# A change to a kernel

A Trainium2 kernel in raw Bass. Each change is traced through the code before it is run; then its result is given, and at the end why.

## The inputs

From the reference program:

~~~python
kernel_name = 'mk_gnn_preln_d1_gnn_r8_ce48a6'
_drawn_inputs = setup_inputs
def setup_inputs(seed: int=0):
    np.random.seed(seed)
    _w = jnp.asarray
    def _rec_inputs():
        import jax
        import jax.numpy as jnp
        _gk = jax.random.key(seed)
        x = -0.000202 + 1 * jax.random.normal(jax.random.fold_in(_gk, 1), (12500, 128), jnp.float32)
        src = jax.random.randint(jax.random.fold_in(_gk, 2), (400000,), 0, 12500, jnp.int32)
        dst = jax.random.randint(jax.random.fold_in(_gk, 3), (400000,), 0, 12500, jnp.int32)
        _o = jnp.argsort(dst, stable=True)
        src = src[_o]
        dst = dst[_o]
        edge_attr_32 = 0.000196303 + 1.00016 * jax.random.normal(jax.random.fold_in(_gk, 11), (400000, 32), jnp.float32)
        return (x, src, dst, edge_attr_32)
    x, src, dst, edge_attr_32 = _rec_inputs()
    def _L0_gnn_setup():
        import jax, jax.numpy as jnp
        import numpy as np
        N, E = (6250, 100000)
        ND, ED, OD = (128, 32, 128)
        key = jax.random.key(seed)
        ks = jax.random.split(key, 12)
        inp = {'x': jax.random.normal(ks[0], (N, ND), dtype=jnp.float32), 'ei': jax.random.randint(ks[1], (2, E), 0, N, dtype=jnp.int64), 'ea': jax.random.normal(ks[2], (E, ED), dtype=jnp.float32), 'w1': jax.random.normal(ks[3], (2 * ND + ED, OD), dtype=jnp.float32) / np.sqrt(2 * ND + ED), 'b1': jnp.zeros((OD,), dtype=jnp.float32), 'w2': jax.random.normal(ks[4], (OD, OD), dtype=jnp.float32) / np.sqrt(OD), 'b2': jnp.zeros((OD,), dtype=jnp.float32), 'w_ih': jax.random.normal(ks[5], (OD, 3 * ND), dtype=jnp.float32) / np.sqrt(OD), 'b_ih': jnp.zeros((3 * ND,), dtype=jnp.float32), 'w_hh': jax.random.normal(ks[6], (ND, 3 * ND), dtype=jnp.float32) / np.sqrt(ND), 'b_hh': jnp.zeros((3 * ND,), dtype=jnp.float32)}
        return inp
    _L0_gnn_all = _L0_gnn_setup()
    _L0_gnn_in = {k: v for k, v in _L0_gnn_all.items() if k in ('w1', 'b1', 'w2', 'b2', 'w_ih', 'b_ih', 'w_hh', 'b_hh')}
    del _L0_gnn_all
    return {'x': x, 'src': src, 'dst': dst, 'edge_attr_32': edge_attr_32, 'L0_gnn_w1': _L0_gnn_in['w1'], 'L0_gnn_b1': _L0_gnn_in['b1'], 'L0_gnn_w2': _L0_gnn_in['w2'], 'L0_gnn_b2': _L0_gnn_in['b2'], 'L0_gnn_w_ih': _L0_gnn_in['w_ih'], 'L0_gnn_b_ih': _L0_gnn_in['b_ih'], 'L0_gnn_w_hh': _L0_gnn_in['w_hh'], 'L0_gnn_b_hh': _L0_gnn_in['b_hh']}
def setup_inputs(seed=0):
    import zlib
    import numpy as np
    out = dict(_drawn_inputs(seed))
    spreads = {'L0_gnn_b1': (0.0, 0.1),
     'L0_gnn_b2': (0.0, 0.1),
     'L0_gnn_b_ih': (0.0, 0.766),
     'L0_gnn_b_hh': (0.0, 0.8)}
    factors = {}
    for name, (base, spread) in spreads.items():
        noise = np.random.default_rng([zlib.crc32(name.encode()), seed]).standard_normal(out[name].shape)
        drawn = base * np.exp(spread * noise) if base else spread * noise
        out[name] = jnp.asarray(drawn.astype(out[name].dtype))
    for name, factor in factors.items():
        out[name] = (out[name] * factor).astype(out[name].dtype)
    return out
~~~

## The kernel

This version passes the check below. Parts that the changes do not touch are left out, as marked.

~~~python
from contextlib import ExitStack
import concourse.bass as bass
from concourse import mybir
ALU = mybir.AluOpType
ACT = mybir.ActivationFunctionType
AX = mybir.AxisListType
F32 = mybir.dt.float32
I32 = mybir.dt.int32
P = 128
EPS = 1e-05
N = 12500
NT = -(-N // P)
# ... lines 13 to 23 stand in the diff
G = 5
# ... lines 25 to 30 stand in the diff
WB = P - ED
W = WB - 1
BMAX = N - W
FN = N // CHUNKS
# ... lines 35 to 37 left out
SETS = ((0, 1, 2), (3, 4))
NSETS = len(SETS)
SET_OF = {s: k for k, members in enumerate(SETS) for s in members}
STARTS = {members[0]: k for k, members in enumerate(SETS)}
ENDS = {members[-1]: k for k, members in enumerate(SETS)}
ONEHOT_PLACE = (0, 1, 2, 0, 1)
# ... lines 44 to 53 stand in the diff
GATES = 3 * D
ROW = D + 4
def gather_tiles(s):
    return T - 1 if s == PICKED else T
def gnn_kernel(nc, x, src_cols, dst_cols, dst_rows, src_tiles, dst_tiles, ea_t, w1, b1, w2, b2, w_ih, b_ih, w_hh, b_hh, out):
    p_rows = nc.dram_tensor("p_rows", [NPAD, D], F32, kind="Internal").ap()
    base_f_dram = nc.dram_tensor("base_f_dram", [CHUNKS, NSETS], F32, kind="Internal").ap()
    base_i_dram = nc.dram_tensor("base_i_dram", [CHUNKS, NSETS], I32, kind="Internal").ap()
    q_rows = nc.dram_tensor("q_rows", [NPAD, D], F32, kind="Internal").ap()
    sum_rows = nc.dram_tensor("sum_rows", [NPAD, ROW], F32, kind="Internal").ap()
    with ExitStack() as ctx:
        def sb(name, shape, dt=F32):
            return ctx.enter_context(nc.sbuf_tensor(name, shape, dt))
        def sem(name):
            return ctx.enter_context(nc.semaphore(name))
        def sems(name, n):
            return [sem(f"{name}{i}") for i in range(n)]
# ... lines 71 to 76 stand in the diff
        stage = [low[:, k * SW:(k + 1) * SW].rearrange("p (n f) -> p n f", f=D) for k in range(2)]
        at = 2 * SW
        dst_nat = low[0:CHUNKS, at:at + G * GE].bitcast(I32)
        at += G * GE
        w1_src = low[:, at:at + D]
        at += D
        w2_sb = low[:, at:at + D]
        at += D
        w2T = low[:, at:at + D]
        at += D
        wih_sb = low[:, at:at + GATES]
# ... lines 88 to 100 stand in the diff
        onehot = sb("onehot", [P, 1 + max(ONEHOT_PLACE), T, WB])
        base_bc = sb("base_bc", [P, CHUNKS * NSETS])
        lhs = sb("lhs", [P, G, T, PGAP])
        dst_row = sb("dst_row", [WB, G, GE], I32)
# ... lines 105 to 108 left out
        w1_dst = sb("w1_dst", [P, D])
        w1_keep = sb("w1_keep", [P, D])
        picked = sb("picked", [P, P])
        idx = sb("idx", [P, G, T], I32)
        count = sb("count", [WB, G])
        set_count = sb("set_count", [WB, NSETS])
        ident = sb("ident", [P, P])
        iota_w = sb("iota_w", [P, W])
# ... lines 117 to 120 left out
        bih_col = sb("bih_col", [P, 3])
        bhh_col = sb("bhh_col", [P, 3])
        brz_col = sb("brz_col", [P, 2])
        eps_col = sb("eps_col", [P, 1])
        stats = sb("stats", [P, 2, NB, 6])
        mv = sb("mv", [P, 2, NB, 2])
# ... lines 127 to 133 stand in the diff
        base_f = sb("base_f", [P, NSETS])
        base_n = sb("base_n", [P, NSETS], I32)
        viol = sb("viol", [P, 4])
        floor_c = sb("floor_c", [P, 1])
        flag_f = sb("flag_f", [1, 1])
        flag_i = sb("flag_i", [1, 1], I32)
# ... lines 140 to 158 left out
        ps = ctx.enter_context(nc.psum_tensor("ps", [P, 4096], F32))
# ... lines 160 to 165 left out
        q_ps = ps[0:W, 0:D]
        iota_ps = ps[:, 512:512 + W]
        last_ps = [ps[:, b * 512:b * 512 + LN] for b in (0, 1, 2, 4)]
        last_back = ps[0:FN, 3584:3584 + LAG * D].rearrange("p (k f) -> p k f", k=LAG)
# ... lines 170 to 187 stand in the diff
        idx_in, ea_in, dst_row_in, rows_in = (sems(n, G) for n in ("idx_in", "ea_in", "dst_row_in", "rows_in"))
        onehot_ready, lhs_ready, pre_ready = (sems(n, G) for n in ("onehot_ready", "lhs_ready", "pre_ready"))
        summed, message_ready, seg_ready = (sems(n, G) for n in ("summed", "message_ready", "seg_ready"))
        h_win_ready, q_ready, rhs_ready, acc_added, counted = (sems(n, NSETS) for n in (
            "h_win_ready", "q_ready", "rhs_ready", "acc_added", "counted"))
# ... lines 193 to 203 stand in the diff
        block = ctx.enter_context(nc.Block())
        def wait(eng, s, value):
            if not (isinstance(value, int) and value <= 0):
                eng.wait_ge(s, value)
# ... lines 208 to 212 left out
        def exists(group):
            return group is not None and not (isinstance(group[0], int) and group[0] >= CHUNKS)
# ... lines 215 to 219 left out
        def over_chunks(eng, body, first=0):
# ... lines 221 to 232 left out
        def choose(eng, fast, general):
            eng.wait_ge(flag_ready, 1)
            misfit = eng.value_load(flag_i[0:1, 0:1], min_val=0, max_val=1)
            with eng.If(misfit == 0):
                fast()
            with eng.Else():
                general()
# ... lines 240 to 248 stand in the diff
            def load_next(i, par):
                sp.wait_ge(x_in[par], i * 16)
                load_x(i * 2 + par, par)
            load_x(0, 0)
            load_x(1, 1)
            sp.dma_start(w1_src, w1[0:D, :]).then_inc(w1_in, 16)
# ... lines 255 to 262 stand in the diff
                    load_next(i + LOADS_AHEAD, par)
                    store(i, par)
# ... lines 265 to 302 stand in the diff
            def load_group(c, s):
                wait(sp, lhs_ready[s], c)
                sp.dma_start(dst_row[:, s, :], dst_rows[bass.ds(c, 1), s * GE:(s + 1) * GE].to_broadcast([WB, GE])).then_inc(dst_row_in[s], 16)
                wait(sp, pre_ready[s], c)
                sp.dma_start(lhs[WB:P, s, :, 0:P],
                             ea_t[:, bass.ds(c * (G * GE) + s * GE, GE)].rearrange("f (t p) -> f t p", t=T)).then_inc(ea_in[s], 16)
            def chunk(c):
                for s in range(G):
                    ahead = after(c, s, AHEAD)
                    if exists(ahead):
# ... lines 313 to 335 stand in the diff
                    sp.wait_ge(rows_in[s], 16 * gather_tiles(s))
                sp.dma_start(g_b1, b1.unsqueeze(0)).then_inc(g_b1_in, 16)
                with sp.Fori(0, NT) as j:
                    sp.wait_ge(g_q_copied, j + 1)
                    sp.dma_start(q_rows[bass.ds(j * P, P), :], g_q).then_inc(g_q_stored, 16)
                with sp.Fori(0, TILES) as t:
                    sp.wait_ge(g_scattered, t * 16 + 16)
                    sp.dma_start(g_src, src_tiles[bass.ds(t, 1), :].rearrange("o p -> p o")).then_inc(g_src_in, 16)
                    sp.dma_start(g_dst, dst_tiles[bass.ds(t, 1), :].rearrange("o p -> p o")).then_inc(g_dst_in, 16)
                    sp.dma_start(lhs[WB:P, 0, 0, 0:P], ea_t[:, bass.ds(t * P, P)]).then_inc(g_ea_in, 16)
                sp.wait_ge(g_scattered, TILES * 16 + 16)
                def load_sums(j):
                    wait(sp, g_sumsT_ready, j)
                    sp.dma_start(g_sum, sum_rows[bass.ds(j * P, P), :]).then_inc(g_sums_in, 16)
                load_sums(0)
                with sp.Fori(1, NT) as j:
                    load_sums(j)
            choose(sp, fast, general)
# ... lines 354 to 361 stand in the diff
            pool.wait_ge(ident_zeroed, 1)
            nc.gpsimd.affine_select(out=ident[:], in_=ident[:], compare_op=ALU.not_equal, fill=1.0, base=0,
                                    pattern=[[-1, P]], channel_multiplier=1).then_inc(consts_ready, 1)
            def normalise(i, par, first):
                pool.wait_ge(shift_ready[par], i + 1)
                if not first:
                    pool.wait_ge(xT_ready[par], i)
                k = ACT_FROM - POOL_FROM
# ... lines 370 to 372 left out
                nc.gpsimd.tensor_tensor(y, xr, scale, ALU.mult).then_inc(scaled[par], 1)
                pool.wait_ge(scaled[par], i + 1)
                nc.gpsimd.tensor_tensor(y, y, offset, ALU.add).then_inc(xn_pool_ready[par], 1)
# ... lines 376 to 427 left out
        def _(act):
            act.dma_start(b2_col[:], b2.unsqueeze(1)).then_inc(bias_in, 16)
            act.dma_start(bih_col[:], b_ih).then_inc(bias_in, 16)
            act.dma_start(bhh_col[:], b_hh).then_inc(bias_in, 16)
# ... lines 432 to 436 left out
            def normalise(i, par, first):
                act.wait_ge(shift_ready[par], i + 1)
                if not first:
                    act.wait_ge(xT_ready[par], i)
                for t in range(ACT_FROM, NB):
                    last = nc.scalar.activation(xn[par][:, t * D:(t + 1) * D],
# ... lines 443 to 454 stand in the diff
                    act.wait_ge(p_stored[par], i * 16)
                nc.scalar.copy(stage[par].rearrange("p n f -> p (n f)"), p_ps[par]).then_inc(p_copied[par], 1)
# ... lines 457 to 502 stand in the diff
            def copy_window(c, k):
                b = nc.values_load(base_i[0:1, bass.ds(c * NSETS + k, 1)], (mybir.EngineType.Activation,), min_val=0, max_val=BMAX,
                                   skip_runtime_bounds_check_because=BASE_IN_RANGE)
# ... lines 506 to 508 left out
                nc.scalar.copy(h_win[:], hT[:, bass.ds(b, W)]).then_inc(h_win_ready[k], 1)
            def copy_q(c, k):
# ... lines 511 to 526 stand in the diff
                act.wait_ge(summed[s], c + 1)
                m = rows[:, s, 0:gather_tiles(s), :]
                nc.scalar.activation(m, m, ACT.Relu).then_inc(message_ready[s], 1)
                if s == PICKED:
                    nc.scalar.activation(rows[:, s, T - 1, :], pre_ps[s % 2][:, (T - 1) * D:GE], ACT.Relu).then_inc(message_ready[s], 1)
            def load_x_fin(n):
                wait(act, out_ready, n)
                act.dma_start(x_fin[:], x[bass.ds(n * FN, FN), :]).then_inc(x_fin_in, 16)
            def gate_activations(n):
                act.wait_ge(gates_ready, n + 1)
                wait(act, upd_ready, n)
                for g in range(2):
                    last = nc.scalar.activation(rz[:, g, :], gate_ps[:, g, :], ACT.Sigmoid, bias=brz_col[:, g:g + 1])
                last.then_inc(rz_ready, 1)
            def candidate(n):
                act.wait_ge(n_pre_ready, n + 1)
                nc.scalar.activation(cand[:], cand[:], ACT.Tanh, bias=bih_col[:, 2:3]).then_inc(cand_ready, 1)
            def store(n):
                act.wait_ge(out_ready, n + 1)
                act.dma_start(out[bass.ds(n * FN, FN), :], out_fin[:]).then_inc(stored, 16)
            def step(c, s):
# ... lines 548 to 551 left out
                if starting[1] in STARTS and exists(starting):
                    copy_window(starting[0], STARTS[starting[1]])
                if s == 0 and ending is not None:
                    load_x_fin(ending)
# ... lines 556 to 564 stand in the diff
                if s == 4 and ending is not None:
                    store(ending)
# ... lines 567 to 574 left out
            def finish_last():
                n = CHUNKS - LAG
                act.wait_ge(seg_ready[1], CHUNKS)
                act.dma_start(last_x, x[N - LN:N, :].rearrange("(k p) f -> p k f", p=FN)).then_inc(x_fin_in, 16)
# ... lines 579 to 597 left out
            def general():
# ... lines 599 to 609 left out
                with act.Fori(0, TILES) as t:
                    act.wait_ge(g_summed, t + 1)
                    nc.scalar.activation(g_p, g_p, ACT.Relu).then_inc(g_message_ready, 1)
                with act.Fori(0, NT) as j:
                    act.wait_ge(g_sumsT_ready, j + 1)
                    nc.scalar.copy(acc[:, bass.ds(j * P, P)], seg_ps[:, 0:P])
                    nc.scalar.copy(deg[0:1, bass.ds(j * P, P)], gate_ps1[0:1, 0:P]).then_inc(g_sumsT_kept, 1)
# ... lines 617 to 620 left out
        def _(dve):
            chain = [0]
            def link(ins):
                chain[0] += 1
# ... lines 625 to 630 stand in the diff
                if not first:
                    dve.reg_add(turn_reg, i, 1)
                    turn = turn_reg
                dve.wait_ge(x_in[par], i * 16 + 16)
                for t in range(NB):
                    last = nc.vector.bn_stats(stats[:, par, t, :], acc[:, bass.ds((i * 2 + par) * (NB * D) + t * D, D)])
                last.then_inc(stats_done[par], 1)
                dve.wait_ge(eps_set, 1)
                dve.wait_ge(stats_done[par], turn)
                for t in range(NB):
                    last = nc.vector.bn_aggr(mv[:, par, t, :], stats[:, par, t, :])
                last.then_inc(aggr_done[par], 1)
# ... lines 643 to 650 left out
            def normalise(i, par, first):
                if not first:
                    dve.wait_ge(xT_ready[par], i)
                for t in range(POOL_FROM):
                    last = nc.vector.tensor_scalar(xn[par][:, t * D:(t + 1) * D],
                                                   acc[:, bass.ds((i * 2 + par) * (NB * D) + t * D, D)],
                                                   mv[:, par, t, 0:1], rstd[:, par, t:t + 1], ALU.subtract, ALU.mult)
                last.then_inc(xn_dve_ready[par], 1)
# ... lines 659 to 666 left out
            with dve.Fori(1, BATCHES // 2 - 1) as i:
                statistics(i, 1, False)
                normalise(i, 0, False)
                scales(i, 1, False)
                statistics(i + 1, 0, False)
# ... lines 672 to 683 stand in the diff
                last = nc.vector.tensor_reduce(gmax[0:CHUNKS, k:k + 1], dn, AX.X, ALU.max)
            link(last)
            link(nc.vector.tensor_scalar(base_f[0:CHUNKS, :], gmin[0:CHUNKS, :], float(BMAX), None, ALU.min))
            nc.vector.tensor_copy(base_n[0:CHUNKS, :], base_f[0:CHUNKS, :]).then_inc(ranges_ready, 1)
            link(nc.vector.tensor_tensor(gmax[0:CHUNKS, :], gmax[0:CHUNKS, :], base_f[0:CHUNKS, :], ALU.subtract))
            nc.vector.tensor_reduce(viol[0:CHUNKS, 0:1], gmax[0:CHUNKS, :], AX.X, ALU.max)
            link(nc.vector.tensor_reduce(viol[0:CHUNKS, 1:2], gmin[0:CHUNKS, :], AX.X, ALU.min))
            nc.vector.tensor_scalar(viol[0:CHUNKS, 0:1], viol[0:CHUNKS, 0:1], float(W - 1), None, ALU.subtract)
# ... lines 692 to 708 stand in the diff
                dve.wait_ge(dst_in, c * 16 + 16)
                wait(dve, onehot_ready[G - 1], c)
                for k, members in enumerate(SETS):
                    tiles = slice(members[0] * T, (members[-1] + 1) * T)
                    last = nc.vector.tensor_scalar(dst_rel[:, tiles], dst_int[:, tiles], base_bc[:, bass.ds(c * NSETS + k, 1)], None,
                                                   ALU.subtract)
                last.then_inc(dst_rel_ready, 1)
            def build_onehot(c, s):
# ... lines 717 to 720 left out
                nc.vector.tensor_tensor(onehot[:, ONEHOT_PLACE[s], :, 0:W],
                                        dst_rel[:, s * T:(s + 1) * T].unsqueeze(2).to_broadcast([P, T, W]),
                                        iota_ps.unsqueeze(1).to_broadcast([P, T, W]), ALU.is_equal).then_inc(onehot_ready[s], 1)
            def build_lhs(c, s):
                dve.wait_ge(dst_row_in[s], c * 16 + 16)
                wait(dve, pre_ready[s], c)
                wait(dve, counted[SET_OF[s]], c)
# ... lines 728 to 730 left out
            def sum_counts(c, k):
                members = SETS[k]
                for s in members:
# ... lines 734 to 749 stand in the diff
                k = gather_tiles(s)
                dve.wait_ge(pre_ready[s], c + 1)
                dve.wait_ge(rows_in[s], c * (16 * k) + 16 * k)
                r = rows[:, s, 0:k, :].rearrange("p t f -> p (t f)")
                nc.vector.tensor_tensor(r, r, pre_ps[s % 2][:, 0:k * D], ALU.add).then_inc(summed[s], 1)
# ... lines 755 to 771 left out
            def update(n):
# ... lines 773 to 778 left out
                nc.vector.tensor_tensor(upd[:], upd[:], cand[:], ALU.add).then_inc(upd_ready, 1)
            def residual(n):
                dve.wait_ge(back_ready, n + 1)
                dve.wait_ge(x_fin_in, n * 16 + 16)
                wait(dve, stored, n * 16)
                nc.vector.tensor_tensor(out_fin[:], x_fin[:], back_ps, ALU.add).then_inc(out_ready, 1)
            def step(c, s):
                n, ending = finishing(c)
                done = before(c, s, AHEAD + 1)
                if done and done[1] in ENDS:
                    if isinstance(c, int) and c == 1:
# ... lines 790 to 795 stand in the diff
                    build_lhs(c, s)
                    if s in ENDS:
                        sum_counts(c, ENDS[s])
                if s != 1 and old:
# ... lines 800 to 806 stand in the diff
                if s == 1 and ending is not None:
                    candidate_pre(ending)
# ... lines 809 to 850 left out
            def general():
# ... lines 852 to 854 left out
                with dve.Fori(0, TILES) as t:
# ... lines 856 to 876 left out
                    assert step[0] == steps
                    nc.vector.tensor_tensor(g_p, g_p, g_q, ALU.add).then_inc(g_summed, 1)
                    nc.vector.tensor_tensor(g_new[:, D:D + 1], g_sum[:, D:D + 1], g_count, ALU.add)
# ... lines 880 to 888 stand in the diff
            pe.wait_ge(consts_ready, 1)
            pe.wait_ge(w1_in, 16)
            def transpose_rows(i, par, first):
                pe.wait_ge(xn_dve_ready[par], i + 1)
                pe.wait_ge(xn_pool_ready[par], i + 1)
                pe.wait_ge(xn_act_ready[par], i + 1)
                if not first:
                    pe.wait_ge(hT_kept[par], i)
                for t in range(NB):
# ... lines 898 to 908 stand in the diff
            transpose_rows(0, 1, True)
# ... lines 910 to 916 stand in the diff
                products(i, 1, False)
            i = BATCHES // 2 - 1
            transpose_rows(i, 1, False)
            products(i, 0, False)
            products(i, 1, False)
# ... lines 922 to 927 stand in the diff
            nc.tensor.matmul(setup_ps[:, 0:GATES], w2T, wih_sb, start=True, stop=True).then_inc(w2ih_ready, 1)
            pe.wait_ge(w2ih_copied, 1)
# ... lines 930 to 937 stand in the diff
                    pe.wait_ge(rhs_ready[old[1]], old[0] + 1)
                pe.wait_ge(h_win_ready[k], c + 1)
                nc.tensor.matmul(q_ps, h_win[:], w1_dst[:], start=True, stop=True).then_inc(q_ready[k], 1)
            def pre_activation(c, s):
                old = before(c, s, {0: 1, 1: 3}.get(s, 2))
                if old and old[1] == PICKED:
                    pe.wait_ge(message_ready[PICKED], old[0] * 2 + 2)
# ... lines 945 to 950 left out
                for t in range(T):
                    gathered = t < gather_tiles(s)
# ... lines 953 to 960 stand in the diff
                k = SET_OF[s]
                pe.wait_ge(onehot_ready[s], c + 1)
                pe.wait_ge(message_ready[s], c * 2 + 2 if s == PICKED else c + 1)
# ... lines 964 to 966 left out
                first, last = s in STARTS, s in ENDS
# ... lines 968 to 974 left out
            def gates(n):
# ... lines 976 to 978 left out
                for g in range(3):
                    cols = slice(g * D, (g + 1) * D)
                    nc.tensor.matmul(gate_ps[:, g, :], w2ih[:, cols], a, start=True, stop=False)
                    last = nc.tensor.matmul(gate_ps[:, g, :], b2ih[0:1, cols], d, start=False, stop=(g == 2))
# ... lines 983 to 1011 left out
            def fast():
# ... lines 1013 to 1030 left out
                for g in (2, 0, 1):
                    cols = slice(g * D, (g + 1) * D)
                    nc.tensor.matmul(last_ps[g], w2ih[:, cols], a, start=(g == 2), stop=False)
                    last = nc.tensor.matmul(last_ps[g], b2ih[0:1, cols], d, start=False, stop=True)
# ... lines 1035 to 1039 left out
                for k in range(LAG):
                    last = nc.tensor.transpose(last_back[:, k, :], last_upd[:, k * FN:(k + 1) * FN], ident[:])
                last.then_inc(back_ready, 1)
            def general():
# ... lines 1044 to 1069 left out
                pe.wait_ge(g_sumsT_kept, NT)
# ... lines 1071 to 1073 left out
def kernel(**inputs):
# ... lines 1075 to 1078 left out
    src = _np.asarray(inputs["src"])
    dst = _np.asarray(inputs["dst"])
    w = {k: _np.ascontiguousarray(inputs["L0_gnn_" + k]) for k in ("w1", "b1", "w2", "b2", "w_ih", "b_ih", "w_hh", "b_hh")}
# ... lines 1082 to 1088 stand in the diff
        "src_tiles": _np.ascontiguousarray(src.reshape(TILES, P)),
        "dst_tiles": _np.ascontiguousarray(dst.reshape(TILES, P)),
        "ea_t": _np.ascontiguousarray(_np.asarray(inputs["edge_attr_32"]).T),
# ... lines 1092 to 1104 left out
~~~

## The check

Each version is built for the chip and then run in the instruction-level simulator with its race detector on. The run must end, and the outputs must be finite and agree with the reference within bounds. A version can fail by a data race, a semaphore race, a deadlock, NaN or inf, wrong values, a read of memory that it has not written, or a refusal by the build. The simulator fills memory that was never written with NaN and refuses most reads of bytes that still belong to an earlier tile.

## Change 1, to the kernel above

~~~diff
--- before.py
+++ after.py
@@ -13,11 +13,9 @@
 NPAD = NT * P
 NB = 7
 LOADS_AHEAD = 4
-N_ZERO_DVE = N // 3
-POOL_FROM = 2
-ACT_FROM = 6
+POOL_FROM = 1
+ACT_FROM = 5
 BATCHES = NT // NB
-TAIL = N - (NT - 1) * P
 assert BATCHES % 2 == 0 and BATCHES * NB == NT
 E = 400000
 T = 5
@@ -25,6 +23,7 @@
 GE = T * P
 GROUPS = E // GE
 CHUNKS = GROUPS // G
+EVEN = CHUNKS // 16 * 16
 TILES = GROUPS * T
 assert CHUNKS * G * GE == E
 ED = 32
@@ -44,10 +43,10 @@
 AHEAD = 3
 PGAP = P + 4
 PICKED = 3
-PICKS_DVE = (8, 8, 8, 8, 0)
-PICKS_ACT = (24, 24, 24, 24, 0)
-N_DVE, N_ACT = sum(PICKS_DVE), sum(PICKS_ACT)
-assert N_DVE + N_ACT == P
+PICKS_DVE = ((0, 8), (32, 8), (64, 8), (96, 8))
+PICKS_ACT = ((8, 24), (40, 24), (72, 24), (104, 24))
+TURN_PICKS = tuple((d[0], d[1] + a[1]) for d, a in zip(PICKS_DVE, PICKS_ACT))
+assert sorted(e for first, n in PICKS_DVE + PICKS_ACT for e in range(first, first + n)) == list(range(P))
 IN_RANGE = "src holds node indices, 0 to N - 1"
 BASE_IN_RANGE = "the window's base is a least node index, and a minimum holds it at BMAX"
 D = 128
@@ -71,6 +70,7 @@
         acc = sb("acc", [P, NPAD])
         xt = acc[:, :].rearrange("p (n f) -> p n f", f=D)
         hT = sb("hT", [P, NPAD])
+        hT_nodes = hT[:, :].rearrange("f (p n) -> f n p", n=NT)
         low = sb("low", [P, NPAD])
         deg = low[0:1, :]
         SW = NB * D
@@ -88,13 +88,11 @@
         at += GATES
         xn = [low[:, at + k * NB * D:at + (k + 1) * NB * D] for k in range(2)]
         at += 2 * NB * D
-        hT_batch = [low[:, at + k * NB * D:at + (k + 1) * NB * D] for k in range(2)]
-        at += 2 * NB * D
         base_i = low[ED:ED + 1, at:at + CHUNKS * NSETS].bitcast(I32)
         at += CHUNKS * NSETS
         assert at <= NPAD
-        pick_dve = low[2 * ED:2 * ED + 1, 0:CHUNKS * N_DVE].bitcast(I32)
-        pick_act = low[3 * ED:3 * ED + 1, 0:CHUNKS * N_ACT].bitcast(I32)
+        picks = low[2 * ED:2 * ED + 1, NPAD - P:NPAD].bitcast(I32)
+        assert at <= NPAD - P
         dst_int = sb("dst_int", [P, G * T], I32)
         dst_rel = sb("dst_rel", [P, G * T])
         rows = sb("rows", [P, G, T, D])
@@ -127,7 +125,6 @@
         std = sb("std", [P, 2, NB])
         rstd = sb("rstd", [P, 2, NB])
         table_load = sb("table_load", [P, 1])
-        zero_col = sb("zero_col", [P, 1])
         shift = sb("shift", [P, 2, NB])
         gmin = sb("gmin", [P, NSETS])
         gmax = sb("gmax", [P, NSETS])
@@ -170,18 +167,17 @@
         xT_ps = [ps[:, k * 1024:k * 1024 + NB * D] for k in range(2)]
         p_ps = [ps[:, 2048 + k * 1024:2048 + k * 1024 + NB * D] for k in range(2)]
         setup_ps = ps[:, 0:512]
-        violT_ps = ps[0:1, 4096 - P:4096 - P + CHUNKS]
+        violT_ps = ps[0:1, 1536:1536 + CHUNKS]
         w1_in, weights_in, bias_in, dst_in, dstn_in = (sem(n) for n in ("w1_in", "weights_in", "bias_in", "dst_in", "dstn_in"))
         ident_zeroed, consts_ready, ranges_ready, viol_ready, violT_ready, flag_ready = (sem(n) for n in (
             "ident_zeroed", "consts_ready", "ranges_ready", "viol_ready", "violT_ready", "flag_ready"))
         base_stored, base_bc_in, base_i_in, eps_set, dve_chain = (sem(n) for n in ("base_stored", "base_bc_in", "base_i_in", "eps_set", "dve_chain"))
         w2T_ready, w2T_copied, w2ih_ready, w2ih_copied = (sem(n) for n in ("w2T_ready", "w2T_copied", "w2ih_ready", "w2ih_copied"))
-        pad_zeroed, x_tail_in = sem("pad_zeroed"), sem("x_tail_in")
         x_in = sems("x_in", 2)
         stats_done, aggr_done, std_ready, rstd_done, shift_ready = (sems(n, 2) for n in (
             "stats_done", "aggr_done", "std_ready", "rstd_done", "shift_ready"))
-        scaled, xn_dve_ready, xn_pool_ready, xn_act_ready, xT_ready, hT_ready, hT_kept = (sems(n, 2) for n in (
-            "scaled", "xn_dve_ready", "xn_pool_ready", "xn_act_ready", "xT_ready", "hT_ready", "hT_kept"))
+        scaled, xn_dve_ready, xn_pool_ready, xn_act_ready, xT_ready, hT_kept = (sems(n, 2) for n in (
+            "scaled", "xn_dve_ready", "xn_pool_ready", "xn_act_ready", "xT_ready", "hT_kept"))
         p_ready, p_copied, p_stored = (sems(n, 2) for n in ("p_ready", "p_copied", "p_stored"))
         dst_rel_ready, ones_set, acc_zeroed, deg_zeroed, iota_kept = (sem(n) for n in (
             "dst_rel_ready", "ones_set", "acc_zeroed", "deg_zeroed", "iota_kept"))
@@ -193,11 +189,12 @@
         gates_ready, rz_ready, n_pre_ready, cand_ready, upd_ready, back_ready, out_ready, x_fin_in, stored = (sem(n) for n in (
             "gates_ready", "rz_ready", "n_pre_ready", "cand_ready", "upd_ready", "back_ready", "out_ready", "x_fin_in", "stored"))
         fin_chain = sem("fin_chain")
-        pick_in, picked_dve, picked_act = (sem(n) for n in ("pick_in", "picked_dve", "picked_act"))
+        picked_dve, picked_act = (sem(n) for n in ("picked_dve", "picked_act"))
+        pick_in = sems("pick_in", len(TURN_PICKS))
         g_zeroed, g_mask_set, g_scattered, g_chain, g_b1_in = (sem(n) for n in ("g_zeroed", "g_mask_set", "g_scattered", "g_chain", "g_b1_in"))
         g_h_ready, g_q_ready, g_q_copied, g_q_stored = (sem(n) for n in ("g_h_ready", "g_q_ready", "g_q_copied", "g_q_stored"))
-        g_src_in, g_dst_in = (sem(n) for n in ("g_src_in", "g_dst_in"))
-        g_gathered = sems("g_gathered", 3)
+        g_src_in, g_dst_in = pick_in[3], sem("g_dst_in")
+        g_gathered = pick_in[0:3]
         g_bc_ready, g_bcT_ready, g_new_ready = (sem(n) for n in ("g_bc_ready", "g_bcT_ready", "g_new_ready"))
         g_ea_in, g_pre_ready, g_summed, g_message_ready, g_seg_ready = (v[0] for v in (ea_in, pre_ready, summed, message_ready, seg_ready))
         g_sums_in, g_sumsT_ready, g_sumsT_kept = (sem(n) for n in ("g_sums_in", "g_sumsT_ready", "g_sumsT_kept"))
@@ -240,9 +237,9 @@
         @block.sync
         def _(sp):
             def load_x(k, par):
-                xv = x[0:(NT - 1) * P, :].rearrange("(n p) f -> p n f", p=P)
+                xv = x.rearrange("(p n) f -> p n f", p=P)
                 sp.dma_start(xt[:, bass.ds(k * NB, NB), :], xv[:, bass.ds(k * NB, NB), :]).then_inc(x_in[par], 16)
-            pv = p_rows.rearrange("(n p) f -> p n f", p=P)
+            pv = p_rows.rearrange("(p n) f -> p n f", p=P)
             def store(i, par):
                 sp.wait_ge(p_copied[par], i + 1)
                 sp.dma_start(pv[:, bass.ds((i * 2 + par) * NB, NB), :], stage[par]).then_inc(p_stored[par], 16)
@@ -255,8 +252,11 @@
             for i in range(1, LOADS_AHEAD):
                 for par in range(2):
                     load_next(i, par)
-            sp.wait_ge(pad_zeroed, 1)
-            sp.dma_start(xt[0:TAIL, NT - 1, :], x[(NT - 1) * P:N, :]).then_inc(x_tail_in, 16)
+            def load_indices(c, s):
+                wait(sp, rows_in[s], c * (16 * gather_tiles(s)))
+                sp.dma_start(idx[:, s, :], src_cols[bass.ds(c * (G * P) + s * P, P), :]).then_inc(idx_in[s], 16)
+            for s in range(G):
+                load_indices(0, s)
             turns = BATCHES // 2 - LOADS_AHEAD
             with sp.Fori(0, turns - 1) as i:
                 for par in range(2):
@@ -265,38 +265,31 @@
             i = turns - 1
             load_next(i + LOADS_AHEAD, 0)
             store(i, 0)
-            k = BATCHES - 1
-            sp.wait_ge(x_in[1], k // 2 * 16)
-            xv = x[0:(NT - 1) * P, :].rearrange("(n p) f -> p n f", p=P)
-            sp.dma_start(xt[:, k * NB:NT - 1, :], xv[:, k * NB:NT - 1, :]).then_inc(x_in[1], 16)
+            load_next(i + LOADS_AHEAD, 1)
             store(i, 1)
-            def load_indices(c, s):
-                wait(sp, rows_in[s], c * (16 * gather_tiles(s)))
-                sp.dma_start(idx[:, s, :], src_cols[bass.ds(c * (G * P) + s * P, P), :]).then_inc(idx_in[s], 16)
-            for s in range(G):
-                load_indices(0, s)
-            part = G * GE // LOADS_AHEAD
-            def load_ranges(k):
-                sp.dma_start(dst_nat[:, k * part:(k + 1) * part], dst_rows[:, k * part:(k + 1) * part]).then_inc(dstn_in, 16)
             store(turns + 0, 0)
-            load_ranges(0)
-            load_ranges(1)
             store(turns + 0, 1)
+            store(turns + 1, 0)
+            store(turns + 1, 1)
+            store(turns + 2, 0)
+            store(turns + 2, 1)
+            store(turns + 3, 0)
+            store(turns + 3, 1)
+            for first, last in ((0, EVEN), (EVEN, CHUNKS)):
+                sp.dma_start(dst_nat[first:last, :], dst_rows[first:last, :]).then_inc(dstn_in, 16)
+            sp.dma_start(w1_dst[:], w1[D:2 * D, :]).then_inc(weights_in, 16)
             sp.dma_start(rhs[WB:P, :, :], w1[2 * D:2 * D + ED, :].unsqueeze(1).to_broadcast([ED, NSETS, D])).then_inc(weights_in, 16)
             sp.dma_start(rhs[W:WB, :, :], b1.unsqueeze(0).unsqueeze(0).to_broadcast([1, NSETS, D])).then_inc(weights_in, 16)
-            store(turns + 1, 0)
-            load_ranges(2)
-            store(turns + 1, 1)
-            sp.dma_start(w1_dst[:], w1[D:2 * D, :]).then_inc(weights_in, 16)
             sp.dma_start(w2_sb, w2).then_inc(weights_in, 16)
-            store(turns + 2, 0)
-            load_ranges(3)
-            store(turns + 2, 1)
             sp.dma_start(wih_sb, w_ih).then_inc(weights_in, 16)
+            sp.dma_start(w1_keep[:], w1[0:D, :]).then_inc(weights_in, 16)
             sp.dma_start(whh_sb[:], w_hh).then_inc(weights_in, 16)
-            store(turns + 3, 0)
-            store(turns + 3, 1)
-            sp.dma_start(w1_keep[:], w1[0:D, :]).then_inc(weights_in, 16)
+            nodes_of = src_tiles.rearrange("(c k) p -> c k p", k=G * T)[:, PICKED * T + T - 1, :]
+            def load_picks(c, s):
+                wait(sp, picked_act, (c - 1) * len(TURN_PICKS) + s + 1)
+                wait(sp, picked_dve, (c - 1) * len(TURN_PICKS) + s + 1)
+                first, n = TURN_PICKS[s]
+                sp.dma_start(picks[:, first:first + n], nodes_of[bass.ds(c, 1), first:first + n]).then_inc(pick_in[s], 16)
             def load_destinations(c):
                 wait(sp, dst_rel_ready, c)
                 sp.dma_start(dst_int[:], dst_cols[:, bass.ds(c * (G * T), G * T)]).then_inc(dst_in, 16)
@@ -313,23 +306,23 @@
                         if not (isinstance(ahead[0], int) and ahead[0] == 0):
                             load_indices(*ahead)
                         load_group(*ahead)
+                        if ahead[1] < len(TURN_PICKS) and not (isinstance(ahead[0], int) and ahead[0] == 0):
+                            load_picks(*ahead)
                     if s == 2 and exists((c + 1, 0)):
                         load_destinations(c + 1)
             def fast():
                 load_destinations(0)
                 for s in range(AHEAD):
                     load_group(0, s)
-                sp.wait_ge(acc_zeroed, 2)
+                for s in range(len(TURN_PICKS)):
+                    load_picks(0, s)
+                sp.wait_ge(acc_zeroed, 1)
                 for par in range(2):
                     sp.wait_ge(p_stored[par], BATCHES // 2 * 16)
-                    sp.wait_ge(hT_kept[par], BATCHES // 2)
-                sp.dma_start(deg[0:1, 0:N], acc[0:1, 0:N]).then_inc(deg_zeroed, 16)
+                    sp.wait_ge(xT_ready[par], BATCHES // 2)
                 sp.wait_ge(ranges_ready, 1)
                 sp.wait_ge(w2ih_copied, 2)
-                tile = PICKED * T + T - 1
-                nodes = src_tiles.rearrange("(c k) p -> k c p", k=G * T)[tile:tile + 1, :, :]
-                for row, first, last in ((pick_dve, 0, N_DVE), (pick_act, N_DVE, P)):
-                    sp.dma_start(row.rearrange("o (c e) -> o c e", e=last - first), nodes[:, :, first:last]).then_inc(pick_in, 16)
+                sp.dma_start(deg[0:1, 0:N], acc[0:1, 0:N]).then_inc(deg_zeroed, 16)
                 over_chunks(sp, chunk)
             def general():
                 for s in range(G):
@@ -354,8 +347,6 @@
         @block.gpsimd
         def _(pool):
             nc.gpsimd.memset(ident[:], 0.0).then_inc(ident_zeroed, 1)
-            nc.gpsimd.memset(xt[:, NT - 1, :], 0.0).then_inc(pad_zeroed, 1)
-            nc.gpsimd.memset(zero_col[:], 0.0)
             nc.gpsimd.iota(iota_w[:], [[1, W]], base=0, channel_multiplier=0, allow_small_or_imprecise_dtypes=True)
             nc.gpsimd.iota(iota_p[:], [[1, 1]], base=0, channel_multiplier=1, allow_small_or_imprecise_dtypes=True)
             nc.gpsimd.iota(floor_c[:], [[1, 1]], base=-FN, channel_multiplier=FN, allow_small_or_imprecise_dtypes=True)
@@ -443,12 +434,9 @@
                                                 acc[:, bass.ds((i * 2 + par) * (NB * D) + t * D, D)], ACT.Identity,
                                                 bias=shift[:, par, t:t + 1], scale=rstd[:, par, t:t + 1])
                 last.then_inc(xn_act_ready[par], 1)
-            def relu_tiles(i, par, first):
+            def relu_tiles(i, par):
                 act.wait_ge(xT_ready[par], i + 1)
-                if not first:
-                    act.wait_ge(p_ready[par], i)
-                nc.scalar.activation(hT_batch[par], xT_ps[par], ACT.Relu).then_inc(hT_ready[par], 1)
-                nc.scalar.activation(hT[:, bass.ds((i * 2 + par) * (NB * D), NB * D)], xT_ps[par], ACT.Relu).then_inc(hT_kept[par], 1)
+                nc.scalar.activation(hT_nodes[:, bass.ds((i * 2 + par) * NB, NB), :], xT_ps[par].rearrange("f (n p) -> f n p", p=P), ACT.Relu).then_inc(hT_kept[par], 1)
             def copy_products(i, par, first):
                 act.wait_ge(p_ready[par], i + 1)
                 if not first:
@@ -457,46 +445,44 @@
             def turn(i, first):
                 deviation(i, 1)
                 normalise(i, 0, False)
-                relu_tiles(i - 1, 1, first)
+                relu_tiles(i - 1, 1)
                 copy_products(i - 1, 0, first)
                 deviation(i + 1, 0)
                 normalise(i, 1, False)
-                relu_tiles(i, 0, False)
+                relu_tiles(i, 0)
                 copy_products(i - 1, 1, first)
             deviation(0, 0)
             deviation(0, 1)
             normalise(0, 0, True)
             deviation(1, 0)
             normalise(0, 1, True)
-            relu_tiles(0, 0, True)
+            relu_tiles(0, 0)
             turn(1, True)
             with act.Fori(2, BATCHES // 2 - 1) as i:
                 turn(i, False)
             i = BATCHES // 2 - 1
             deviation(i, 1)
             normalise(i, 0, False)
-            relu_tiles(i - 1, 1, False)
+            relu_tiles(i - 1, 1)
             copy_products(i - 1, 0, False)
             normalise(i, 1, False)
-            relu_tiles(i, 0, False)
+            relu_tiles(i, 0)
             copy_products(i - 1, 1, False)
-            relu_tiles(i, 1, False)
+            relu_tiles(i, 1)
             copy_products(i, 0, False)
             copy_products(i, 1, False)
+            act.wait_ge(ranges_ready, 1)
+            act.dma_start(base_f_dram, base_f[0:CHUNKS, :]).then_inc(base_stored, 16)
+            act.dma_start(base_i_dram, base_n[0:CHUNKS, :]).then_inc(base_stored, 16)
             act.wait_ge(w2T_ready, 1)
             nc.scalar.copy(w2T, setup_ps[:, 0:D]).then_inc(w2T_copied, 1)
+            act.wait_ge(base_stored, 32)
+            act.dma_start(base_i, base_i_dram.rearrange("(o c) g -> o (c g)", o=1)).then_inc(base_i_in, 16)
+            act.dma_start(base_bc[:], base_f_dram.rearrange("(o c) g -> o (c g)", o=1).to_broadcast([P, CHUNKS * NSETS])).then_inc(base_bc_in, 16)
             act.wait_ge(w2ih_ready, 1)
             nc.scalar.copy(w2ih[:], setup_ps[:, 0:GATES]).then_inc(w2ih_copied, 1)
             act.wait_ge(w2ih_ready, 2)
             nc.scalar.copy(b2ih[:], setup_ps[0:1, 0:GATES]).then_inc(w2ih_copied, 1)
-            act.wait_ge(ranges_ready, 1)
-            act.dma_start(base_f_dram, base_f[0:CHUNKS, :]).then_inc(base_stored, 16)
-            act.dma_start(base_i_dram, base_n[0:CHUNKS, :]).then_inc(base_stored, 16)
-            act.wait_ge(base_stored, 32)
-            act.dma_start(base_i, base_i_dram.rearrange("(o c) g -> o (c g)", o=1)).then_inc(base_i_in, 16)
-            act.dma_start(base_bc[:], base_f_dram.rearrange("(o c) g -> o (c g)", o=1).to_broadcast([P, CHUNKS * NSETS])).then_inc(base_bc_in, 16)
-            act.wait_ge(consts_ready, 1)
-            nc.scalar.copy(acc[:, N_ZERO_DVE:N], zero_col[:].to_broadcast([P, N - N_ZERO_DVE])).then_inc(acc_zeroed, 1)
             act.wait_ge(base_i_in, 16)
             for par in range(2):
                 act.wait_ge(hT_kept[par], BATCHES // 2)
@@ -511,16 +497,17 @@
                 act.wait_ge(q_ready[k], c + 1)
                 wait(act, pre_ready[SETS[k][-1]], c)
                 nc.scalar.copy(rhs[0:W, k, :], q_ps).then_inc(rhs_ready[k], 1)
+            def wait_picks(c, s):
+                act.wait_ge(pick_in[s], c * 16 + 16)
+                wait(act, pre_ready[PICKED], c)
             def load_picks(c, s):
-                if isinstance(c, int) and c == 0:
-                    act.wait_ge(pick_in, 32)
+                first, n = PICKS_ACT[s]
                 _, nodes = nc.values_load_multi_w_load_instructions(
-                    pick_act[0:1, bass.ds(c * N_ACT + sum(PICKS_ACT[:s]), PICKS_ACT[s])], (mybir.EngineType.Activation,),
+                    picks[0:1, first:first + n], (mybir.EngineType.Activation,),
                     min_val=0, max_val=N - 1, skip_runtime_bounds_check_because=IN_RANGE)
                 return nodes
             def pick_columns(c, s, nodes):
-                wait(act, pre_ready[PICKED], c)
-                for e, node in enumerate(nodes, N_DVE + sum(PICKS_ACT[:s])):
+                for e, node in enumerate(nodes, PICKS_ACT[s][0]):
                     last = nc.scalar.copy(picked[:, e:e + 1], hT[:, bass.ds(node, 1)])
                 last.then_inc(picked_act, 1)
             def relu_message(c, s):
@@ -556,9 +543,12 @@
                 if s == 2 and ending is not None:
                     candidate(ending)
                 old = before(c, s, 2)
+                picking = exists((c, s)) and s < len(PICKS_ACT)
+                if picking:
+                    wait_picks(c, s)
                 if old:
                     relu_message(*old)
-                if exists((c, s)) and PICKS_ACT[s]:
+                if picking:
                     pick_columns(c, s, load_picks(c, s))
                 if s == 0 and ending is not None:
                     gate_activations(ending)
@@ -625,6 +615,7 @@
                 ins.then_inc(dve_chain, 1)
                 dve.wait_ge(dve_chain, chain[0])
             nc.vector.memset(eps_col[:], EPS).then_inc(eps_set, 1)
+            nc.vector.memset(lhs[2 * ED:WB, :, :, 0:P], 1.0).then_inc(ones_set, 1)
             turn_reg = dve.alloc_register("turn")
             def statistics(i, par, first):
                 turn = 1
@@ -672,12 +663,19 @@
                 normalise(i, 1, False)
                 scales(i + 1, 0, False)
             i = BATCHES // 2 - 1
-            dve.wait_ge(x_tail_in, 16)
             statistics(i, 1, False)
             normalise(i, 0, False)
             scales(i, 1, False)
             normalise(i, 1, False)
-            dve.wait_ge(dstn_in, 16 * LOADS_AHEAD)
+            for par in range(2):
+                dve.wait_ge(xT_ready[par], BATCHES // 2)
+            nc.vector.memset(acc[:, 0:N], 0.0).then_inc(acc_zeroed, 1)
+            dve.wait_ge(bias_in, 48)
+            nc.vector.tensor_tensor(brz_col[:], bih_col[:, 0:2], bhh_col[:, 0:2], ALU.add)
+            dve.wait_ge(hT_kept[0], BATCHES // 2)
+            dve.wait_ge(consts_ready, 1)
+            nc.vector.tensor_copy(iota_ps, iota_w[:]).then_inc(iota_kept, 1)
+            dve.wait_ge(dstn_in, 32)
             for k, members in enumerate(SETS):
                 dn = dst_nat[:, members[0] * GE:(members[-1] + 1) * GE]
                 nc.vector.tensor_reduce(gmin[0:CHUNKS, k:k + 1], dn, AX.X, ALU.min)
@@ -692,17 +690,12 @@
             dve.wait_ge(consts_ready, 1)
             link(nc.vector.tensor_tensor(viol[0:CHUNKS, 1:2], floor_c[0:CHUNKS, :], viol[0:CHUNKS, 1:2], ALU.subtract))
             nc.vector.tensor_tensor(viol[0:CHUNKS, 2:3], viol[0:CHUNKS, 0:1], viol[0:CHUNKS, 1:2], ALU.max).then_inc(viol_ready, 1)
-            for par in range(2):
-                dve.wait_ge(xT_ready[par], BATCHES // 2)
-            nc.vector.memset(acc[:, 0:N_ZERO_DVE], 0.0).then_inc(acc_zeroed, 1)
-            dve.wait_ge(bias_in, 48)
-            nc.vector.tensor_tensor(brz_col[:], bih_col[:, 0:2], bhh_col[:, 0:2], ALU.add)
+            dve.wait_ge(violT_ready, 1)
+            link(nc.vector.tensor_reduce(flag_f[:], violT_ps, AX.X, ALU.max))
+            nc.vector.tensor_scalar(flag_i[:], flag_f[:], 0.0, None, ALU.is_gt).then_inc(flag_ready, 1)
             dve.wait_ge(base_bc_in, 16)
             dve.wait_ge(base_i_in, 16)
             nc.vector.tensor_scalar(node_at[:], base_bc[:], iota_p[:], None, ALU.add).then_inc(ones_set, 1)
-            nc.vector.memset(lhs[2 * ED:WB, :, :, 0:P], 1.0).then_inc(ones_set, 1)
-            dve.wait_ge(hT_kept[0], BATCHES // 2)
-            nc.vector.tensor_copy(iota_ps, iota_w[:]).then_inc(iota_kept, 1)
             dve.wait_ge(ones_set, 2)
             dve.wait_ge(iota_kept, 1)
             def relative(c):
@@ -734,16 +727,17 @@
                     dve.wait_ge(lhs_ready[s], c + 1)
                 wait(dve, seg_ready[members[-1]], c)
                 nc.vector.tensor_reduce(set_count[0:W, k:k + 1], count[0:W, members[0]:members[-1] + 1], AX.X, ALU.add).then_inc(counted[k], 1)
+            def wait_picks(c, s):
+                dve.wait_ge(pick_in[s], c * 16 + 16)
+                wait(dve, pre_ready[PICKED], c)
             def load_picks(c, s):
-                if isinstance(c, int) and c == 0:
-                    dve.wait_ge(pick_in, 32)
+                first, n = PICKS_DVE[s]
                 _, nodes = nc.values_load_multi_w_load_instructions(
-                    pick_dve[0:1, bass.ds(c * N_DVE + sum(PICKS_DVE[:s]), PICKS_DVE[s])], (mybir.EngineType.DVE,),
+                    picks[0:1, first:first + n], (mybir.EngineType.DVE,),
                     min_val=0, max_val=N - 1, skip_runtime_bounds_check_because=IN_RANGE)
                 return nodes
             def pick_columns(c, s, nodes):
-                wait(dve, pre_ready[PICKED], c)
-                for e, node in enumerate(nodes, sum(PICKS_DVE[:s])):
+                for e, node in enumerate(nodes, PICKS_DVE[s][0]):
                     last = nc.vector.tensor_copy(picked[:, e:e + 1], hT[:, bass.ds(node, 1)])
                 last.then_inc(picked_dve, 1)
             def add_pre(c, s):
@@ -790,6 +784,9 @@
                         dve.wait_ge(deg_zeroed, 16)
                     add_segments(done[0], ENDS[done[1]])
                 old = before(c, s, 2)
+                picking = exists((c, s)) and s < len(PICKS_DVE)
+                if picking:
+                    wait_picks(c, s)
                 if s == 1 and old:
                     add_pre(*old)
                 if exists((c, s)):
@@ -800,7 +797,7 @@
                     add_pre(*old)
                 if old:
                     build_onehot(*old)
-                if exists((c, s)) and PICKS_DVE[s]:
+                if picking:
                     pick_columns(c, s, load_picks(c, s))
                 if s == 1 and exists((c, s)):
                     relative(c)
@@ -880,9 +877,6 @@
                     dve.wait_ge(g_seg_ready, t + 1)
                     nc.vector.tensor_tensor(g_new[:, 0:D], g_sum[:, 0:D], seg_ps[:, 0:D], ALU.add).then_inc(g_new_ready, 1)
                 over_fin(dve, fin)
-            dve.wait_ge(violT_ready, 1)
-            link(nc.vector.tensor_reduce(flag_f[:], violT_ps, AX.X, ALU.max))
-            nc.vector.tensor_scalar(flag_i[:], flag_f[:], 0.0, None, ALU.is_gt).then_inc(flag_ready, 1)
             choose(dve, fast, general)
         @block.tensor
         def _(pe):
@@ -898,11 +892,11 @@
                     last = nc.tensor.transpose(xT_ps[par][:, t * D:(t + 1) * D], xn[par][:, t * D:(t + 1) * D], ident[:])
                 last.then_inc(xT_ready[par], 1)
             def products(i, par, first):
-                pe.wait_ge(hT_ready[par], i + 1)
+                pe.wait_ge(hT_kept[par], i + 1)
                 if not first:
                     pe.wait_ge(p_copied[par], i)
                 for t in range(NB):
-                    last = nc.tensor.matmul(p_ps[par][:, t * D:(t + 1) * D], hT_batch[par][:, t * D:(t + 1) * D], w1_src,
+                    last = nc.tensor.matmul(p_ps[par][:, t * D:(t + 1) * D], hT_nodes[:, (i * 2 + par) * NB + t, :], w1_src,
                                             start=True, stop=True)
                 last.then_inc(p_ready[par], 1)
             transpose_rows(0, 0, True)
@@ -910,7 +904,7 @@
             products(0, 0, True)
             transpose_rows(1, 0, False)
             products(0, 1, True)
-            with pe.Fori(1, BATCHES // 2 - 1) as i:
+            for i in range(1, BATCHES // 2 - 1):
                 transpose_rows(i, 1, False)
                 products(i, 0, False)
                 transpose_rows(i + 1, 0, False)
@@ -922,6 +916,8 @@
             for par in range(2):
                 pe.wait_ge(hT_kept[par], BATCHES // 2)
                 pe.wait_ge(p_copied[par], BATCHES // 2)
+            pe.wait_ge(viol_ready, 1)
+            nc.tensor.transpose(violT_ps, viol[0:CHUNKS, 2:3], ident[0:CHUNKS, 0:CHUNKS]).then_inc(violT_ready, 1)
             pe.wait_ge(weights_in, 16 * 7)
             nc.tensor.transpose(setup_ps[:, 0:D], w2_sb, ident[:]).then_inc(w2T_ready, 1)
             pe.wait_ge(w2T_copied, 1)
@@ -930,8 +926,6 @@
             pe.wait_ge(bias_in, 48)
             nc.tensor.matmul(setup_ps[0:1, 0:GATES], b2_col[:], wih_sb, start=True, stop=True).then_inc(w2ih_ready, 1)
             pe.wait_ge(w2ih_copied, 2)
-            pe.wait_ge(viol_ready, 1)
-            nc.tensor.transpose(violT_ps, viol[0:CHUNKS, 2:3], ident[0:CHUNKS, 0:CHUNKS]).then_inc(violT_ready, 1)
             def window_product(c, k):
                 old = set_before(c, k)
                 if old:
@@ -953,8 +947,8 @@
                     last = nc.tensor.matmul(pre_ps[s % 2][:, t * D:(t + 1) * D], lhs[:, s, t, 0:P],
                                             rhs[:, k, :], start=True, stop=gathered)
                     if not gathered:
-                        pe.wait_ge(picked_dve, (c + 1) * sum(n > 0 for n in PICKS_DVE))
-                        pe.wait_ge(picked_act, (c + 1) * sum(n > 0 for n in PICKS_ACT))
+                        pe.wait_ge(picked_dve, (c + 1) * len(PICKS_DVE))
+                        pe.wait_ge(picked_act, (c + 1) * len(PICKS_ACT))
                         last = nc.tensor.matmul(pre_ps[s % 2][:, t * D:(t + 1) * D], picked[:], w1_keep[:], start=False, stop=True)
                 last.then_inc(pre_ready[s], 1)
             def segment_sums(c, s):
@@ -1082,7 +1076,7 @@
     for k in ("b_ih", "b_hh"):
         w[k] = _np.ascontiguousarray(w[k].reshape(3, D).T)
     laid = {
-        "x": _np.ascontiguousarray(inputs["x"]),
+        "x": _np.concatenate([_np.asarray(inputs["x"]), _np.zeros((NPAD - N, D), _np.float32)]),
         "src_cols": _np.ascontiguousarray(src.reshape(GROUPS, T, P).transpose(0, 2, 1).reshape(GROUPS * P, T)),
         "dst_cols": _np.ascontiguousarray(dst.reshape(GROUPS * T, P).T),
         "dst_rows": _np.ascontiguousarray(dst.reshape(CHUNKS, G * GE)),
~~~

### Trace

1. The hunks in order.
   - Constants: POOL_FROM 2→1, ACT_FROM 6→5; N_ZERO_DVE and TAIL go; EVEN = CHUNKS//16*16 is new; the pick tables become (first, n) pairs.
   - Buffers: `hT_nodes` is a strided view of hT; hT_batch goes; `picks` sits at low[64, NPAD-128:NPAD]; zero_col goes.
   - PSUM and semaphores: violT_ps moves to column 1536 (bank 3); pad_zeroed, x_tail_in and hT_ready go; pick_in becomes four, shared with g_src_in and g_gathered.
   - sync: x and p_rows use "(p n)"; index loads come earlier; dst_nat comes in two DMAs; load_picks runs per chunk; the deg wait changes.
   - gpsimd: two memsets go. scalar: relu writes hT_nodes once; base DMAs come earlier; wait_picks is new.
   - vector: the acc memset covers 0:N; iota copy and flag come earlier. tensor: products read hT_nodes; the loop is unrolled; violT comes earlier. Host: x is padded.

2. Sizes. N=12500, NT=98, NPAD=12544, BATCHES=14, GE=640, GROUPS=625, CHUNKS=125, EVEN=112, TILES=3125, FN=100. Low: 2·896=1792; dst_nat 3200 → 4992; w1_src 5120; w2_sb 5248; w2T 5376; wih 384 → 5760; xn 2·896 → 7552 or later with any hidden line; base_i 250 → about 7802. The assert `at <= NPAD - P` is 12416. It holds.

3. Node order. `x.rearrange("(p n) f -> p n f", p=P)` puts node p·98+n at partition p, slot n; x is now [12544,128]. Transposing slot n yields columns p. hT_nodes "f (p n) -> f n p" maps slot n, p to column p·98+n, so hT is in node order. p_rows uses the same layout, so product slot n at partition p becomes row p·98+n. Is the shape of `x` used elsewhere? `x[bass.ds(n * FN, FN), :]` and `x[N - LN:N, :]` use node rows. These agree.

4. Padding rows 12500..12543 are zero: variance 0, std = sqrt(EPS), finite. They land in hT columns ≥ 12500. Earlier padding was zero as well.

5. relu output: hT_nodes[:, ds((2i+par)·7, 7), :] is 128×7×128 with steps 1 and 98; the input is xT_ps as "f (n p)", 7×128. Shapes match. SBUF strided output on ScalarE is legal. In the matmul, stationary operand `hT_nodes[:, (i * 2 + par) * NB + t, :]` is [128,128] with step 98 elements; within FWL's range to 1024. The loop is unrolled, so i is a Python integer. The two remaining calls with i = 6 are integers.

6. hT_kept is waited by products as i+1: relu increments once per batch. Relu no longer needs p_ready, since hT is written once. transpose_rows waits hT_kept[par] ≥ i before overwriting xT_ps: one relu now is the only reader. Closed.

7. Does hT written by relu coincide with a reader of different columns at word granularity? Batches write disjoint interleaved columns while PE reads other slots. Addresses are disjoint elements. A detector based on bounding boxes would be unknown; byte exact access has no overlap.

8. x loads. sp loads batches 0..7 upfront, then load_next for i=0,1 in the Fori with turns=7-4=3, then i=2: load_next(6,0), load_next(6,1), each waiting x_in[par] ≥ i·16 for ordering. Last batch index 13 covers slots 91..97, the full seven. Statistics waits x_in[1] ≥ 7·16. Seven loads per parity increment x_in 7 times; earlier the eighth came from the split. load_next's wait x_in[par] ≥ i·16 with i=4 needs 4 loads complete. Is x_in[par] shared by several in-flight loads? load_next(1,0) waits x_in[0] ≥ 16, so they are serialised per parity. Closed.

9. Stores: in Fori store(i,par) for 0..1, then i=2, then turns+0..3 = 3..6. Seven each. copy_products waits p_stored ≥ i·16, one outstanding per parity. Store's p_rows view [P, n, f] has 128 partitions. Closed.

10. dst_nat: rows 0:112 and 112:125, each +16; vector waits 32. Partitions 0..124 are written. dst_nat in low shares no bytes with stage or xn. picks lies at partition 64 columns 12416.., while deg is row 0. During setup nothing there is written in fast. When is `deg` (low[0, 0:N]) overwritten? The DMA to deg covers row 0 columns 0..12499 and so overwrites stage, dst_nat, w1_src, w2_sb, w2T, wih and xn at partition 0. Waits: acc_zeroed 1; p_stored both; xT_ready both ≥ 7 (xn read by PE finished); ranges_ready (dst_nat). w2ih_copied 2 covers w2T and wih reads. w1_src is read by products: p_stored 7 implies them. base_i is at row 32. Is ranges_ready after both reductions on vector? base_n's tensor_copy follows `link`, which waited for the last gmax reduction; gmin k reads precede it in a FIFO engine whose completions precede the last. Closed.

11. acc memset. It waits xT_ready ≥ 7 for both parities. Readers of acc: statistics (vector), normalise on all three engines, whose outputs PE waited for before the last transposes. Ordered. It writes 0:N. One increment; `sp.wait_ge(acc_zeroed, 1)`. Lines with other acc_zeroed waits, if any, are left out; the printed fast waits 1. add_segments follows on vector itself; in step, `c == 1` has a deg_zeroed wait and hidden lines. Is the vector self-dependency acc memset → add_segments ordered? Deg waiting is on DMA deg_zeroed, which itself followed acc_zeroed. Closed when that wait precedes the add.

12. iota_ps is ps[:, 512:512+W], bank 1, with W = 95. The vector writes iota_ps after xT_ready both ≥ 7 and hT_kept[0] ≥ 7. xT_ps[0] spans columns 0..895 (banks 0,1); xT_ps[1] spans 1024..1919 (banks 2,3). The last read of xT_ps[0] is relu(6,0), hT_kept[0]=7. Bank 1 is then free; setup_ps is bank 0. Closed.

13. violT_ps at 1536 is bank 3: xT_ps[1] uses it until relu(6,1). PE waits hT_kept[par] ≥ 7 for both before the transpose. p_ps begins at 2048. Vector reads violT after violT_ready. Later users of bank 3 on PE: the fast path after flag_ready in `choose`, which follows the read. Gate_ps and others may lie there, but every engine passes `choose`. Closed.

14. Could the reordering deadlock? Vector: waits for xT, bias, hT_kept[0], consts, dstn_in; then viol_ready; violT_ready from PE, which waits hT_kept, p_copied (scalar) and viol_ready. Scalar: after copy_products waits ranges_ready, issues base DMAs, then waits w2T_ready. PE transposes violT, then waits weights_in ≥ 112. Count of weights: w1_dst, rhs ×2, w2, wih, w1_keep, whh: seven. Sync issues them after stores. No cycle. Vector then base_bc_in, base_i_in from scalar after w2T copy. Closed.

15. ones_set: the memset on lhs rows 64..95 moves early, giving +1; node_at gives +1; wait 2. Count remains two. Partition start 64, 32 rows: WB=96. Does load_group write lhs[WB:P] only? Yes. dst_rel and build_lhs write rows 0..94 after. Row 95 keeps the ones. lhs is used by general in row 0 and for lhs[96:128]; disjoint.

16. picks double use: one row of 128 values per chunk. load_picks(c, s) on sync waits picked_act and picked_dve ≥ (c-1)·4+s+1, meaning turn s of chunk c-1 is complete. The range for s=0 is first 0, n 32: DVE 0..7, ACT 8..31. Loads into registers precede the copies that use them, so the last copy's completion follows the register reads. Closed for the first engine and the second alike.

17. pick_in[s] counts: c·16+16, one DMA per chunk. Is a second in flight? The next load awaits picked of the former, which awaited pick_in. Closed. Sync calls load_picks for `ahead`, three steps ahead: at c=0, s=2, ahead = (1,0) loads picks turn 0 requiring picked ≥ 1, done at step (0,0). For c=0 all four are loaded in fast. At (0,3): ahead (1,1); (0,4): (1,2); (1,0): (1,3) requires turn 3 of chunk 0. No cycle: picks at (c,s) depend only on pre_ready[PICKED] ≥ c, from the previous chunk.

18. Deadlock test on wait_picks being moved before add_pre and relu_message. At step (c,s) vector waits pre_ready[3] ≥ c, then add_pre of two steps back. At (1,0): pre_ready[3] ≥ 1, pre-activation (0,3). PE's pre_activation for s=3 uses pre_ps[1], needing its old user: `before(c, s, {0:1,1:3}.get(s,2))` → (0,1), summed[1]. add_pre(0,1) runs at vector step (0,3), relu(0,1) at ACT step (0,3). Both precede (1,0). The window product for set 1 needs h_win(0,1), copied by ACT at an earlier start. rhs_ready[1] comes from copy_q in hidden lines of the ACT step. lhs_ready[3] is built at vector step (0,3). Picked turn 3 at step (0,3) on both. Everything predates step (1,0). The old code waited at the same step, after add_pre(0,3), which itself needs pre_ready[3] ≥ 1; at (1,0) `before` by 2 is (0,3). So the earlier wait closes no cycle. Closed.

19. The picks' first operand `picks[:, first:first+n]` at partition 64, DMA from nodes_of[ds(c,1), ...] of shape [1, n]: src_tiles "(c k) p" with k=25, index 19, shape [125,128]. Good. The bitcast target I32 matches src. IN values are node indices for tile T-1 of group 3.

20. General path: g_src_in is pick_in[3], g_gathered pick_in[0:3]. Are pick_in increments made only in fast? fast and general are exclusive branches, so the counts start at zero. idx loads precede `choose` as before; general waits rows_in.

21. Normaliser split: vector t=0, pool t=1..4, ACT 5..6; `k = ACT_FROM - POOL_FROM` still 4. Pool buffers sized by k in hidden lines see the same count. With consts_ready, the removed zero_col memset had no own increment, and the hidden count of consts_ready is unaltered.

22. The scalar wait on `consts_ready` before its acc copy is gone; ACT read ident or iota nowhere visible. eps_set still precedes. bias_in is 3·16 and brz_col is read by ACT only after later chains. DVE's `brz_col` precedes flag_ready on the in-order queue, and later linked operations complete after it.

23. Forecast: no printed line breaks. The riskiest access is the moved deg DMA over row 0 of low, closed by acc_zeroed, p_stored, xT_ready, ranges_ready and w2ih_copied 2; next is picks reuse, closed by the picked_act and picked_dve waits. A pass is expected, with residual doubt in hidden lines.

Verdict before the run: it passes the check (chance of passing: 77 in 100).

### Result

The version passed the check. It also gave the right result on a Trainium2 chip.

## Why change 1 passed

A near version failed with a data race:

~~~text
RaceCondition: Serialization hazard (Pool instruction with Q7 core 4 writing SBUF partitions 64-79 then Pool instruction with Q7 core 0 writing SBUF partitions 64-79): the earlier instruction is Pool instruction #9 and engine Pool is only synchronized with Pool instructions through #4 when the current instruction issues; two Q7 cores both reading, or both writing, the same 16 SBUF partitions at the same time can corrupt data and hang the Pool engine (seen on trn2 hardware). Make the Pool engine wait for the earlier instruction's completion before it issues the current one.
Earlier instruction:
[cut]
~~~

From that version to this one:

~~~diff
--- before.py
+++ after.py
@@ -351,6 +351,5 @@
             nc.gpsimd.iota(iota_p[:], [[1, 1]], base=0, channel_multiplier=1, allow_small_or_imprecise_dtypes=True)
             nc.gpsimd.iota(floor_c[:], [[1, 1]], base=-FN, channel_multiplier=FN, allow_small_or_imprecise_dtypes=True)
-            nc.gpsimd.memset(lhs[2 * ED:WB, :, :, 0:P], 1.0).then_inc(ident_zeroed, 1)
-            pool.wait_ge(ident_zeroed, 2)
+            pool.wait_ge(ident_zeroed, 1)
             nc.gpsimd.affine_select(out=ident[:], in_=ident[:], compare_op=ALU.not_equal, fill=1.0, base=0,
                                     pattern=[[-1, P]], channel_multiplier=1).then_inc(consts_ready, 1)
@@ -617,4 +616,5 @@
                 dve.wait_ge(dve_chain, chain[0])
             nc.vector.memset(eps_col[:], EPS).then_inc(eps_set, 1)
+            nc.vector.memset(lhs[2 * ED:WB, :, :, 0:P], 1.0).then_inc(ones_set, 1)
             turn_reg = dve.alloc_register("turn")
             def statistics(i, par, first):
@@ -697,5 +697,5 @@
             dve.wait_ge(base_i_in, 16)
             nc.vector.tensor_scalar(node_at[:], base_bc[:], iota_p[:], None, ALU.add).then_inc(ones_set, 1)
-            dve.wait_ge(ones_set, 1)
+            dve.wait_ge(ones_set, 2)
             dve.wait_ge(iota_kept, 1)
             def relative(c):
~~~

The place where this version could most easily have broken is the early fill of `lhs` rows 64 to 95. It holds because `nc.vector.memset(lhs[2 * ED:WB, :, :, 0:P], 1.0).then_inc(ones_set, 1)` runs on Vector, and `dve.wait_ge(ones_set, 2)` counts it with the `node_at` increment.

The near version put the same memset on Pool, right after three `iota` calls, with its wait `pool.wait_ge(ident_zeroed, 2)` only behind it. By the message, cores are counted from the operand's start: in a start-64 write core 0 owns partitions 64-79, and in a start-0 write core 4 owns them. The later instruction is therefore the `lhs` memset. The earlier one, Pool #9, is likely the `floor_c` iota; the message does not name it.

The rule is the message's: two Q7 cores may not both write the same 16 partitions without a completion wait between. The Trainium skill's GPSIMD Engine Reference agrees that consecutive Pool instructions are no barrier between cores.

In this version the printed setup writes of Pool (`ident`, the three iotas, `affine_select`) all start at partition 0, so each core keeps its own partitions. Before change 1 the memset also stood on Vector.

The trace in hindsight. No single step decided the forecast; it was right because the traced places held, though step 7 left the detector open. Step 15 reached the `lhs` memset and recounted `ones_set` to two, but no step tested Pool's cores.

Step 8 is false: "earlier the eighth came from the split". `x_in` had seven increments per parity before as well; the split tail counted on `x_tail_in`.

Step 17 is false: picks "depend only on pre_ready[PICKED] ≥ c". `wait_picks` also waits `pick_in[s]` at `c * 16 + 16`.

Step 10 is false where it says "During setup nothing there is written in fast": `load_picks(0, s)` fills `picks` in `fast`, before the `deg` DMA. No harm follows, since `picks` is at partition 64 and `deg` at partition 0.

Step 15 is false where it lets `dst_rel` write rows of `lhs`: `dst_rel` is a tensor of its own, and `relative` writes only that. Step 5's range for FWL has no bearing, because `hT` is F32 and the Trainium skill's page on TensorE gives FWL only to dtypes other than FP32.

Steps 11, 13 and 15 rest partly on left-out lines (`acc_zeroed` waits, bank 3's later users, `build_lhs`). The pass settles step 7's doubt about the detector and, for this run, steps 14 and 18 on deadlock. The general path's outcome is not shown.

To carry over. When a change moves a Pool write to an operand that starts at another partition, check for a completion wait between it and earlier Pool writes to those partitions, counting the Q7 cores from each operand's start.
